# A change to a kernel

A Trainium2 kernel in raw Bass. Each change is traced through the code before it is run; then its result is given, and at the end why.

## The inputs

From the reference program:

~~~python
kernel_name = 'mk_gnn_preln_d2_gnn_r32_623a99'
~~~

The reference program's inputs, by name, type and shape:

~~~text
x: float32 [3125, 64]
src: int32 [103125]
dst: int32 [103125]
edge_attr_64: float32 [103125, 64]
edge_weight: float32 [103125]
L0_gnn_We1: float32 [192, 64]
L0_gnn_be1: float32 [64]
L0_gnn_We2: float32 [64, 64]
L0_gnn_be2: float32 [64]
L0_gnn_We3: float32 [64, 64]
L0_gnn_be3: float32 [64]
L0_gnn_Wn1: float32 [128, 64]
L0_gnn_bn1: float32 [64]
L0_gnn_Wn2: float32 [64, 64]
L0_gnn_bn2: float32 [64]
L0_gnn_Wn3: float32 [64, 64]
L0_gnn_bn3: float32 [64]
L1_gnn_var_u: float32 [64, 8]
L1_gnn_var_c: float32 [8]
L1_gnn_var_w: float32 [8, 64, 64]
L1_gnn_var_b: float32 [64]
~~~

## The kernel

This version passes the check below. Parts that the changes do not touch are left out, as marked.

~~~python
from contextlib import ExitStack
import concourse.bass as bass
from concourse import mybir
F32 = mybir.dt.float32
I32 = mybir.dt.int32
BF16 = mybir.dt.bfloat16
ALU = mybir.AluOpType
ACT = mybir.ActivationFunctionType
AX_X = mybir.AxisListType.X
N = 3125
E = 103125
D = 64
M = 8
P = 125
NB = N // P
NT = E // P
TG = 3
NG = NT // TG
GE = TG * P
PAIRS = NG // 2
TRASH = N
LANES = 128
ROWS = N + 2 * P
IC = 75
NIC = NT // IC
DC = D + 1
ZC = M * D
RB = 4
TURNS = NG // RB
WG = 16
WM = WG * M
PARTS = 3
WP = WG * PARTS
ROUND = 1.5 * 2.0 ** 23
CB = 4
NCH = -(-NB // CB)
CW = CB * P
OB = 7
NOC = -(-NB // OB)
EPS = 1e-5
KEY = 4096.0
LL = 64
HV = D + M
HW = HV + 2 * LL
SHIFTS = TURNS - 2
EP = E // P
def chunk_blocks(c):
    return range(c * CB, min(NB, c * CB + CB))
def chunk_cols(c):
    return c * CW, min(N, c * CW + CW)
def out_blocks(c):
    return c * OB, min(NB, c * OB + OB)
def build_gnn(nc, a, out):
    tA = nc.dram_tensor("table_src", (N, D), F32, kind="Internal").ap()
    tB = nc.dram_tensor("table_dst", (N, D), F32, kind="Internal").ap()
    tU = nc.dram_tensor("table_logit_src", (N, M), F32, kind="Internal").ap()
    tB3 = nc.dram_tensor("table_dst_parts", (N * PARTS, D), BF16, kind="Internal").ap()
    tU3 = nc.dram_tensor("table_logit_src_parts", (N * PARTS, M), BF16, kind="Internal").ap()
    tV = nc.dram_tensor("table_logit_dst", (N, M), F32, kind="Internal").ap()
    tZ = nc.dram_tensor("table_value_dst", (N * M, D), F32, kind="Internal").ap()
    tZrow = tZ.rearrange("(n m) f -> n (m f)", m=M)
    tH = nc.dram_tensor("table_node_and_list", (N, HW), F32, kind="Internal").ap()
    tE = nc.dram_tensor("keys_and_weights", (2 * (E + LL),), F32, kind="Internal").ap()
    tE1 = tE.rearrange("(r c) -> r c", c=1)
    tK = nc.dram_tensor("keys", (E + EP,), F32, kind="Internal").ap()
    sum0 = [nc.dram_tensor(f"sum0_{q}", (ROWS, DC), F32, kind="Internal").ap() for q in range(TG)]
    sum1 = [nc.dram_tensor(f"sum1_{q}", (ROWS, D), F32, kind="Internal").ap() for q in range(TG)]
    with ExitStack() as ctx:
        def sb(name, shape, dt=F32):
            return ctx.enter_context(nc.sbuf_tensor(name, shape, dt))
        def sem(name):
            return ctx.enter_context(nc.semaphore(name))
        bank = [ctx.enter_context(nc.psum_tensor(f"bank{k}", [128, 512], F32)) for k in range(8)]
        ident = sb("ident", [128, 128])
        tri = sb("tri", [P, P])
        ones = sb("ones", [P, P])
        trash = sb("trash", [P, 1])
        w_ab = sb("w_ab", [DC, 2 * D])
        w_ex = sb("w_ex", [128, D])
        w2 = sb("w2", [DC, D])
        w3 = sb("w3", [DC, D])
        wn1h = sb("wn1h", [DC, D])
        wn1a = sb("wn1a", [D, D])
        wn2 = sb("wn2", [DC, D])
        wn3 = sb("wn3", [DC, D])
        w_z = sb("w_z", [DC, M, D])
        w_u = sb("w_u", [DC, 2 * M])
        vb = sb("vb", [P, D])
        eps_col = sb("eps_col", [P, 1])
        iota_g = sb("iota_g", [P, WG])
        part = sb("part", [WP, 1])
        node_of = sb("node_of", [WP, 1])
        no_key = sb("no_key", [1, EP])
        src_i = sb("src_i", [P, NT + RB * TG], I32)
        dst_i = sb("dst_i", [P, NT + RB * TG], I32)
        src_f = sb("src_f", [P, NT])
        dst_f = sb("dst_f", [P, NT])
        wgt = sb("wgt", [P, NT])
        key_back = sb("key_back", [P, NT])
        base_g = sb("base_g", [P, NG])
        base_p = sb("base_p", [WP, NG])
        rel_g = sb("rel_g", [P, NT])
        first_of = sb("first_of", [1, NG], I32)
        span = sb("span", [P, 4])
        flag = sb("flag", [1, 8])
        flag_i = sb("flag_i", [1, 2], I32)
        deg = sb("deg", [P, 2, NB])
        deg_up = sb("deg_up", [P, 2, NB])
        start_i = sb("start_i", [LANES, NB], I32)
        pairs = sb("pairs", [P, SHIFTS + 1])
        proof = sb("proof", [P, 4])
        x = sb("x", [P, NB, D])
        h = sb("h", [P, NB, D])
        hv = sb("hv", [P, NB, HV])
        st = sb("st", [P, 4, NB])
        hT = sb("hT", [DC, N])
        sT = sb("sT", [DC, N])
        nT2 = sb("nT2", [DC, N])
        ab = sb("ab", [P, NB, 2 * D])
        sm = sb("sm", [LANES, TG, NB, DC])
        urow = sb("urow", [P, NB, M])
        sq = ab[:, :, 0:D]
        yT = sT[0:D, :]
        smf = sm[:].rearrange("p q b f -> p (q b f)")
        raw = smf[0:IC, 0:3 * NIC * P].rearrange("p (k c e) -> p k c e", k=3, e=P)
        rawi = ab[0:IC].rearrange("p b f -> p (b f)")[:, 0:2 * NIC * P].bitcast(I32).rearrange(
            "p (k c e) -> p k c e", k=2, e=P)
        KS = smf[0:P, 0:EP + SHIFTS]
        KQ = smf[0:P, EP + SHIFTS:2 * EP + SHIFTS]
        lists = smf[:, 0:NB * 2 * LL].rearrange("p (b f) -> p b f", b=NB)
        X = sb("X", [128, RB, TG, 2 * D])
        XT = sb("XT", [128, RB, GE])
        H1 = sb("H1", [DC, RB, GE])
        H2 = sb("H2", [P, RB, TG, DC])
        KBT = sb("KBT", [WP, RB, GE], I32)
        OT = sb("OT", [WP, RB, GE], BF16)
        BW = sb("BW", [WP, RB, D], BF16)
        OE = sb("OE", [P, RB, TG, WG])
        slot_s = sb("slot_s", [LANES, RB, TG], I32)
        G = sb("G", [LANES, RB, TG, HW])
        UW = sb("UW", [WP, RB, M], BF16)
        EQW = sb("EQW", [P, TG, 2, LL])
        found = sb("found", [P, NT, 2])
        Q = sb("Q", [P, 2, TG, M, WG])
        R = sb("R", [DC, M, RB, WG])
        L = sb("L", [P, RB, TG, M])
        EX = sb("EX", [P, RB, TG, M])
        r4 = sb("r4", [P, 5, TG])
        g_list = G[0:P, :, :, HV:HW].rearrange("p j q (k t) -> p j q k t", t=2)
        Y = sb("Y", [P, 2, TG, D])
        KB = sb("KB", [P, 2, GE], I32)
        S = sb("S", [P, 2, TG, P])
        SL = sb("SL", [P, TG, P])
        dd = sb("dd", [P, 4, TG])
        C = sb("C", [P, 2, TG, DC])
        slot_d = sb("slot_d", [P, 2, TG], I32)
        slot_c = sb("slot_c", [P, 2, TG], I32)
        U = sb("U", [P, 2, TG, M])
        V = sb("V", [P, 2, TG, M])
        Z = sb("Z", [P, 2, TG, ZC])
# ... lines 161 to 171 left out
        x_in = sem("x_in")
        const_ready = sem("const_ready")
        pool_memset = sem("pool_memset")
        dve_step = sem("dve_step")
# ... lines 176 to 211 left out
        g_gather = [sem(f"g_gather{j}") for j in range(RB)]
        f_T, f_XT, f_OT, f_h1, f_H1, f_h2, f_H2, f_OE, f_seg, f_acc, f_KQ = (
            sem(f"f_{n}") for n in ("T", "XT", "OT", "h1", "H1", "h2", "H2", "OE", "seg", "acc", "KQ"))
        u_OT, u_U, u_log, u_max, u_L, u_EX, u_EQ, u_EW, u_found, u_sum, u_den, u_rec, u_scale, u_head, u_OH = (
# ... lines 216 to 230 left out
        FIRST = 4
        HALVES = (("'", range(FIRST)), ('"', range(FIRST, NCH)))
        def blocks_in(chunks):
            return chunk_blocks(chunks[0])[0], chunk_blocks(chunks[-1])[-1] + 1
        class Steps:
            def __init__(self):
                self.n, self.at = 0, {}
            def add(self, *names):
                for name in names:
                    self.n += 1
                    self.at[name] = self.n
        dv, ac, pe_ = Steps(), Steps(), Steps()
        LN = ("mean", "xc", "sq", "var", "rstd", "norm", "relu")
# ... lines 244 to 263 left out
                    *(("x1", c) for c in (k - 2,) if c >= 0))
        for half, chunks in HALVES:
            pe_.add(*(("h'T", c) for c in chunks), ("u", half))
        def done_dve(eng, name):
            eng.wait_ge(dve_step, dv.at[name])
        def done_act(eng, name):
            eng.wait_ge(act_step, ac.at[name])
        def done_pe(eng, name):
            eng.wait_ge(pe_step, pe_.at[name])
        DEPTH = 6
        DEPTH1 = 2 * RB + 1
        def over_groups(eng, body, depth=DEPTH):
            for s in range(2 * RB):
                body(s // RB, s % RB)
            with eng.Fori(2, TURNS) as t:
                for j in range(RB):
                    body(t, j)
            for s in range(TURNS * RB, NG + depth):
                body(s // RB, s % RB)
        def back(step, t, j, k):
            jk = (j - k) % RB
            tk = t + (j - k - jk) // RB
            if not isinstance(t, int) or 0 <= RB * tk + jk < NG:
                step(tk, jk)
        def done(eng, counter, t, j, k=0):
            g = RB * t + j - k
            if not isinstance(t, int) or g >= 0:
                eng.wait_ge(counter, g + 1)
        def turns_done(eng, counter, t, j):
            if not isinstance(t, int) or t > 0:
                eng.wait_ge(counter, t)
        def load_flag(eng):
            eng.wait_ge(flag_ready, 1)
            return eng.value_load(flag_i[0:1, 0:1], min_val=0, max_val=1)
        def load_proof(eng):
            eng.wait_ge(proof_ready, 1)
            return eng.value_load(flag_i[0:1, 1:2], min_val=0, max_val=1)
        edge_in = a["edge_attr_64"]
        nodes = "(b p) f -> p b f"
        CONSTS = 17
        WIN_SPAN = []
        WL = 19
        block = ctx.enter_context(nc.Block())
        @block.sync
        def _(sp):
            sp.dma_start(rawi[:, 0], a["src"].rearrange("(c q p) -> q c p", q=IC, p=P)).then_inc(idx_in, 16)
            sp.dma_start(rawi[:, 1], a["dst"].rearrange("(c q p) -> q c p", q=IC, p=P)).then_inc(idx_in, 16)
            sp.dma_start(raw[:, 2], a["edge_weight"].rearrange("(c q p) -> q c p", q=IC, p=P)).then_inc(idx_in, 16)
            sp.dma_start(x[:], a["x"].rearrange(nodes, p=P)).then_inc(x_in, 16)
            We1 = a["L0_gnn_We1"]
            loads = [
                (w_ex[0:D, :], We1[0:D, :]),
                (w_ab[0:D, 0:D], We1[D:2 * D, :]),
                (w_ab[0:D, D:2 * D], We1[2 * D:3 * D, :]),
                (w_ab[D:DC, 0:D], a["L0_gnn_be1"].unsqueeze(0)),
                (w2[0:D, :], a["L0_gnn_We2"]), (w2[D:DC, :], a["L0_gnn_be2"].unsqueeze(0)),
                (w3[0:D, :], a["L0_gnn_We3"]), (w3[D:DC, :], a["L0_gnn_be3"].unsqueeze(0)),
                (wn1h[0:D, :], a["L0_gnn_Wn1"][0:D, :]), (wn1h[D:DC, :], a["L0_gnn_bn1"].unsqueeze(0)),
                (wn1a[:], a["L0_gnn_Wn1"][D:2 * D, :]),
                (wn2[0:D, :], a["L0_gnn_Wn2"]), (wn2[D:DC, :], a["L0_gnn_bn2"].unsqueeze(0)),
                (wn3[0:D, :], a["L0_gnn_Wn3"]), (wn3[D:DC, :], a["L0_gnn_bn3"].unsqueeze(0)),
                (w_z[0:D], a["L1_gnn_var_w"].rearrange("m c d -> c m d")),
                (w_u[0:D, M:2 * M], a["L1_gnn_var_u"]), (w_u[D:DC, M:2 * M], a["L1_gnn_var_c"].unsqueeze(0)),
                (vb[:], a["L1_gnn_var_b"].partition_broadcast(P)),
            ]
            sp.wait_ge(pool_memset, 1)
            for dst, src in loads:
                sp.dma_start(dst, src).then_inc(weights_in, 16)
            done_act(sp, ("ab", NCH - 1))
            sp.dma_start(tA.rearrange(nodes, p=P), ab[:, :, 0:D]).then_inc(tA_out, 16)
            flag_ = load_flag(sp)
            with sp.If(flag_):
                def rows0w(t, j):
                    g = RB * t + j
                    done(sp, f_T, t, j, RB)
                    sp.dma_start(X[0:P, j, :, 0:D], edge_in[bass.ds(g * GE, GE), :].rearrange("(q p) f -> p q f", p=P)
                                 ).then_inc(x_load[j], 16)
                    done(sp, f_OT, t, j, RB)
                    sp.sem_inc(sp_go, 1)
# ... lines 343 to 351 left out
                sp.wait_ge(b_out, 16)
                over_groups(sp, lambda t, j: back(rows0w, t, j, 0))
            with sp.Else():
                sp.dma_start(tB.rearrange(nodes, p=P), ab[:, :, D:2 * D]).then_inc(table_out, 16)
# ... lines 356 to 358 left out
                def rows0(i, j):
                    g = 2 * i + j
                    sp.wait_ge(pe_g[0], g * PE0 + P0_T)
                    sp.wait_ge(dve_g[0], g * DVE0 + D0_S)
                    sp.dma_start(X[0:P, j, :, 0:D], edge_in[bass.ds(g * GE, GE), :].rearrange("(q p) f -> p q f", p=P)
                                 ).then_inc(rows_in[0][j], 16)
                    sp.dma_start(KB[:, j, :], a["dst"][bass.ds(g * GE, GE)].partition_broadcast(P)
                                 ).then_inc(rows_in[0][j], 16)
# ... lines 367 to 383 left out
            def rows1w(t, j):
                g = RB * t + j
                done(sp, u_OT, t, j, RB)
                sp.sem_inc(sp_go, 1)
                sp.dma_start(KBT[:, j, :], a["dst"][bass.ds(g * GE, GE)].partition_broadcast(WP)
                             ).then_inc(kbt_load[1][j], 16)
                done(sp, u_U, t, j, RB)
                sp.sem_inc(sp_go, 1)
                first = sp.value_load(first_of[0:1, bass.ds(g, 1)], min_val=0, max_val=N - WG)
                sp.dma_start(UW[:, j, :], tU3[bass.ds(first * PARTS, WP), :]).then_inc(uw_load[j], 16)
            sp.wait_ge(u_out, 16)
            over_groups(sp, lambda t, j: back(rows1w, t, j, 0))
            proof_ = load_proof(sp)
            with sp.If(proof_):
# ... lines 398 to 407 left out
                def rows1(i, j):
                    g = 2 * i + j
                    sp.wait_ge(dve_g[1], g * DVE1 + D1_S)
                    sp.dma_start(KB[:, j, :], a["src"][bass.ds(g * GE, GE)].partition_broadcast(P)
                                 ).then_inc(rows_in[1][j], 16)
                with sp.Fori(0, PAIRS) as i:
                    rows1(i, 0)
                    rows1(i, 1)
                rows1(PAIRS, 0)
                for q in range(TG):
                    sp.wait_ge(scat[1][q], 16 * NG)
                for q in range(TG):
                    sp.dma_start(sm[0:P, q, :, 0:D], sum1[q][0:N, :].rearrange(nodes, p=P)).then_inc(sums1_in, 16)
            for c in range(NOC):
                b0, b1 = out_blocks(c)
                sp.wait_ge(y_ready, c + 1)
                sp.dma_start(out[b0 * P:b1 * P, :].rearrange(nodes, p=P), h[:, b0:b1, :]).then_inc(y_out, 16)
            sp.wait_ge(y_out, 16 * NOC)
        @block.gpsimd
        def _(pool):
            pool.memset(w_ab[:], 0.0)
            pool.memset(w_u[:], 0.0).then_inc(pool_memset, 1)
            pool.memset(ident[:], 0.0).then_inc(const_ready, 1)
            pool.wait_ge(const_ready, 1)
            pool.affine_select(out=ident[:], in_=ident[:], compare_op=ALU.not_equal, fill=1.0, base=0,
                               pattern=[[-1, 128]], channel_multiplier=1).then_inc(const_ready, 1)
            pool.wait_ge(const_ready, 2)
            pool.memset(tri[:], 1.0).then_inc(const_ready, 1)
            pool.wait_ge(const_ready, 3)
            pool.affine_select(out=tri[:], in_=tri[:], compare_op=ALU.is_gt, fill=0.0, base=0,
                               pattern=[[-1, P]], channel_multiplier=1).then_inc(const_ready, 1)
            pool.iota(trash[:], [[0, 1]], base=TRASH, channel_multiplier=1,
                      allow_small_or_imprecise_dtypes=True).then_inc(const_ready, 1)
            pool.iota(part[:], [[0, 1]], base=0, channel_multiplier=1,
                      allow_small_or_imprecise_dtypes=True).then_inc(const_ready, 1)
            pool.iota(iota_g[:], [[1, WG]], base=0, channel_multiplier=0,
                      allow_small_or_imprecise_dtypes=True).then_inc(const_ready, 1)
            for n, (what, value) in enumerate((
                    (slot_s[:], 0), (start_i[:], 0),
                    (hT[D:DC, :], 1.0), (H1[D:DC, :, :], 1.0), (H2[:, :, :, D:DC], 1.0),
                    (src_i[:, NT:], 0), (sT[:], 0.0), (nT2[D:DC, :], 1.0),
                    (w_z[D:DC], 0.0), (R[:], 0.0))):
                pool.wait_ge(const_ready, CONSTS - 10 + n)
                pool.memset(what, value).then_inc(const_ready, 1)
            def gathers0w(t, j):
                done(pool, slots_ready[0], t, j)
                pool.sem_inc(pool_go, 1)
                for q in range(TG):
                    pool.indirect_dma_start(X[:, j, q, D:2 * D], None, tA,
                                            bass.IndirectOffsetOnAxis(ap=slot_s[:, j, q:q + 1], axis=0)
                                            ).then_inc(gat_a[0][j], 16)
            def gathers1w(t, j):
                done(pool, slots_ready[1], t, j)
                pool.sem_inc(pool_go, 1)
                for q in range(TG):
                    pool.indirect_dma_start(G[:, j, q, :], None, tH,
                                            bass.IndirectOffsetOnAxis(ap=slot_s[:, j, q:q + 1], axis=0)
                                            ).then_inc(g_gather[j], 16)
            def gathers(l, i, j):
                g = 2 * i + j
                pool.wait_ge((slots_ready[0], slots_g)[l], g + 1)
                pool.sem_inc(pool_go, 1)
                for q in range(TG):
                    to_a = X[0:P, j, q, D:2 * D] if l == 0 else U[:, j, q, :]
                    to_b = Y[:, j, q, :] if l == 0 else Z[:, j, q, :]
                    pool.indirect_dma_start(to_a, None, tA if l == 0 else tU,
                                            bass.IndirectOffsetOnAxis(ap=slot_s[0:P, j, q:q + 1], axis=0)
                                            ).then_inc(gat_a[l][j], 16)
                    pool.indirect_dma_start(to_b, None, tB if l == 0 else tZrow,
                                            bass.IndirectOffsetOnAxis(ap=slot_d[:, j, q:q + 1], axis=0)
                                            ).then_inc(gat_b[l][j], 16)
                    if l == 1:
                        pool.indirect_dma_start(V[:, j, q, :], None, tV,
                                                bass.IndirectOffsetOnAxis(ap=slot_d[:, j, q:q + 1], axis=0)
                                                ).then_inc(gat_b[1][j], 16)
            def scatters(l, i, j):
                g = 2 * i + j
                for q in range(TG):
                    pool.wait_ge(scat[l][q], 16 * g)
                    pool.sem_inc(retired[l], 1)
                pool.wait_ge(dve_g[l], g * (DVE0, DVE1)[l] + (D0_C, D1_C)[l] + 2 * (DVE0, DVE1)[l])
                pool.sem_inc(pool_go, 1)
                for q in range(TG):
                    pool.indirect_dma_start((sum0, sum1)[l][q],
                                            bass.IndirectOffsetOnAxis(ap=slot_c[:, j, q:q + 1], axis=0),
                                            C[:, j, q, 0:(DC, D)[l]], None, compute_op=ALU.add
                                            ).then_inc(scat[l][q], 16)
            def by_pairs(l):
                gathers(l, 0, 0)
                with pool.Fori(0, PAIRS) as i:
                    gathers(l, i, 1)
                    scatters(l, i, 0)
                    gathers(l, i + 1, 0)
                    scatters(l, i, 1)
                scatters(l, PAIRS, 0)
            pool.wait_ge(tA_out, 16)
            flag_ = load_flag(pool)
            with pool.If(flag_):
                over_groups(pool, lambda t, j: back(gathers0w, t, j, 0))
            with pool.Else():
                pool.wait_ge(keys_out, 64)
# ... lines 509 to 522 left out
            pool.wait_ge(hv_out, 32)
            over_groups(pool, lambda t, j: back(gathers1w, t, j, 0))
            proof_ = load_proof(pool)
            with pool.If(proof_):
# ... lines 527 to 536 left out
        def _(act):
            def norm_std(t, b0, b1):
                done_dve(act, ("var", t))
                act.activation(st[:, 2, b0:b1], st[:, 1, b0:b1], ACT.Sqrt, bias=eps_col[:, 0:1], scale=1.0 / D
                               ).then_inc(act_step, 1)
            def slots(l, i, j):
                g = 2 * i + j
                act.copy(slot_s[0:P, j, :], src_i[:, bass.ds(g * TG, TG)])
                act.copy(slot_d[:, j, :], dst_i[:, bass.ds(g * TG, TG)]).then_inc((slots_ready[0], slots_g)[l], 1)
# ... lines 546 to 559 left out
            def group0(i, j):
                g = 2 * i + j
                act.wait_ge(pe_g[0], (g + 2) * PE0 + P0_T)
                act.copy(XT[:, j, :], bank[j % 2][:, 0:GE]).then_inc(act_g[0], 1)
                slots(0, i + 1, j)
                act.wait_ge(pe_g[0], (g + 2) * PE0 + P0_H1)
                act.activation(H1[0:D, j, :], bank[2 + j % 2][0:D, 0:GE], ACT.Relu).then_inc(act_g[0], 1)
                act.wait_ge(pe_g[0], (g + 2) * PE0 + P0_H2)
                act.activation(H2[:, j, :, 0:D], bank[4 + j % 2][0:P, 0:TG * D].rearrange("p (q f) -> p q f", q=TG),
                               ACT.Relu).then_inc(act_g[0], 1)
            act.wait_ge(const_ready, CONSTS)
            done_dve(act, ("turned_f", 5))
            act.sem_inc(act_g[0], 2 * ACT0)
            act.sem_inc(act_g[1], 2 * ACT1)
            def edge_keys():
                act.wait_ge(keys_ready, 1)
                act.copy(key_w[:, :, :, 0], key_raw)
                act.copy(key_w[:, :, :, 1], raw[:, 2]).then_inc(keys_split, 1)
                act.wait_ge(keys_split, 1)
                act.dma_start(tE[0:2 * E].rearrange("(c q p t) -> q c p t", q=IC, p=P, t=2), key_w
                              ).then_inc(keys_out, 16)
                act.dma_start(tK[0:E].rearrange("(c q p) -> q c p", q=IC, p=P), key_raw).then_inc(keys_out, 16)
                act.dma_start(tE[2 * E:].unsqueeze(0), no_key[:, 0:2 * LL]).then_inc(keys_out, 16)
                act.dma_start(tK[E:].unsqueeze(0), no_key[:]).then_inc(keys_out, 16)
            def slots_w(l, t, j):
                act.copy(slot_s[0:P, j, :], src_i[:, bass.ds((RB * t + j) * TG, TG)]).then_inc(slots_ready[l], 1)
            def turned_w(t, j):
                done(act, f_T, t, j)
                done(act, f_h1, t, j, RB)
                act.copy(XT[:, j, :], bank[j % 2][:, 0:GE]).then_inc(f_XT, 1)
                slots_w(0, t + 1, j)
            def hidden1_w(t, j):
                done(act, f_h1, t, j)
                done(act, f_h2, t, j, RB)
                act.activation(H1[0:D, j, :], bank[2 + j % 2][0:D, 0:GE], ACT.Relu).then_inc(f_H1, 1)
            def hidden2_w(t, j):
                done(act, f_h2, t, j)
                done(act, f_seg, t, j, RB)
                act.activation(H2[:, j, :, 0:D], bank[4 + j % 2][0:P, 0:TG * D].rearrange("p (q f) -> p q f", q=TG),
                               ACT.Relu).then_inc(f_H2, 1)
            def body0w(t, j):
                back(turned_w, t, j, 0)
                back(hidden1_w, t, j, 1)
                back(hidden2_w, t, j, 2)
                if isinstance(t, int) and (t, j) == (1, 0):
                    act.wait_ge(keys_out, 64)
                    act.dma_start(KS[:, 0:EP], tK[0:E].rearrange("(p i) -> p i", p=P)).then_inc(keys_in, 16)
                    act.dma_start(KS[:, EP:], tK[EP:EP + E].rearrange("(p i) -> p i", p=P)[:, 0:SHIFTS]
                                  ).then_inc(keys_in, 16)
# ... lines 609 to 614 left out
            with act.Else():
# ... lines 616 to 627 left out
                act.sem_inc(sT_ready, 1)
            def hidden(s, to, from_, c):
                lo, hi = chunk_cols(c)
                done_pe(act, (s, c))
                act.activation(to[0:D, lo:hi], bank[from_ + c % 2][0:D, 0:hi - lo], ACT.Relu).then_inc(act_step, 1)
            for k in range(NCH + 1):
                if k < NCH:
# ... lines 635 to 643 left out
            def group1(i, j):
                g = 2 * i + j
                act.wait_ge(dve_g[1], (g + 2) * DVE1 + D1_SUB)
                act.activation(EX[:, j], L[:, j], ACT.Exp).then_inc(act_g[1], 1)
                act.wait_ge(pe_g[1], (g + 2) * PE1 + P1_C)
                slots(1, i + 1, j)
            def exps_w(t, j):
                done(act, u_L, t, j)
                act.activation(EX[:, j], L[:, j], ACT.Exp).then_inc(u_EX, 1)
            def neighbours_w(t, j):
                done(act, u_agg, t, j)
                slots_w(1, t + 1, j)
                turns_done(act, u_y, t, j)
                act.copy(R[0:D, :, j, :], bank[2 + j % 2][0:D, 0:WM].rearrange("c (m n) -> c m n", m=M)
                         ).then_inc(u_R, 1)
            def body1w(t, j):
                back(exps_w, t, j, 1)
                back(neighbours_w, t, j, 2)
# ... lines 662 to 680 left out
        def _(dve):
            def step(ins):
                ins.then_inc(dve_step, 1)
            windows = [0]
            def win(ins):
                windows[0] += 1
                ins.then_inc(win_dve, 1)
                dve.wait_ge(win_dve, windows[0])
            def layer_norm(t, b0, b1, to):
                xs, hs, sqs = x[:, b0:b1, :], h[:, b0:b1, :], sq[:, b0:b1, :]
                step(dve.tensor_reduce(st[:, 0, b0:b1], xs, AX_X, ALU.add))
# ... lines 692 to 702 left out
                done_dve(dve, ("norm", t))
                step(dve.tensor_scalar(to, hs, 0.0, None, ALU.max))
            dve.memset(eps_col[:], EPS)
            dve.memset(no_key[:], -1.0)
# ... lines 707 to 714 left out
            step(dve.tensor_scalar(w_u[0:D, 0:M], w_u[0:D, M:2 * M], -1.0, None, ALU.mult))
            dve.wait_ge(const_ready, 2)
            step(dve.tensor_copy(w_ex[D:2 * D, :], ident[D:2 * D, D:2 * D]))
            for k in range(6):
# ... lines 719 to 729 left out
            win(dve.tensor_copy(first_of[:], base_g[0:1, :]))
            dve.wait_ge(const_ready, 7)
            win(dve.tensor_scalar(node_of[:], part[:], 1.0 / PARTS, -1.0 / PARTS, ALU.mult, ALU.add))
            win(dve.tensor_scalar(node_of[:], node_of[:], ROUND, None, ALU.add))
# ... lines 734 to 753 left out
            dve.sem_inc(dve_g[1], 2 * DVE1)
            dve.wait_ge(const_ready, CONSTS)
            def equal_rows(l, i, j, keys):
                g = 2 * i + j
# ... lines 758 to 776 left out
            def group0(i, j):
                g = 2 * i + j
                base = (g + 2) * DVE0
                equal_rows(0, i, j, dst_f)
                dve.wait_ge(gat_a[0][j], (i + 1) * 16 * TG)
                dve.wait_ge(gat_b[0][j], (i + 1) * 16 * TG)
                dve.tensor_tensor(X[0:P, j, :, D:2 * D], X[0:P, j, :, D:2 * D], Y[:, j], ALU.add).then_inc(dve_g[0], 1)
                dve.wait_ge(pe_g[0], (g + 2) * PE0 + P0_C)
                dve.tensor_copy(C[:, j], bank[6 + j % 2][0:P, 0:TG * DC].rearrange("p (q f) -> p q f", q=TG)
                                ).then_inc(dve_g[0], 1)
            def window_t(l, t, j):
                dve.wait_ge(kbt_load[l][j], (t + 1) * 16)
                done(dve, (f_h1, u_U)[l], t, j, RB)
                dve.tensor_scalar(OT[:, j, :], KBT[:, j, :], base_p[:, bass.ds(RB * t + j, 1)], None,
                                  ALU.is_equal).then_inc((f_OT, u_OT)[l], 1)
            def window_e(t, j):
                done(dve, f_seg, t, j, RB)
                dve.tensor_tensor(OE[:, j], iota_g[:].unsqueeze(1).to_broadcast([P, TG, WG]),
                                  rel_g[:, bass.ds((RB * t + j) * TG, TG)].unsqueeze(2).to_broadcast([P, TG, WG]),
                                  ALU.is_equal).then_inc(f_OE, 1)
            def add_window(t, j):
                done(dve, f_seg, t, j)
                done(dve, f_acc, t, j, 1)
                first = dve.value_load(first_of[0:1, bass.ds(RB * t + j, 1)], min_val=0, max_val=N - WG)
                to = sT[:, bass.ds(first, WG)]
                dve.tensor_tensor(to, to, bank[6 + j % 2][0:DC, 0:WG], ALU.add).then_inc(f_acc, 1)
            def same_keys(t):
                dve.tensor_tensor(KQ, KS[:, 0:EP], KS[:, bass.ds(t - 1, EP)], ALU.is_equal).then_inc(f_KQ, 1)
            def count_same(t):
                dve.wait_ge(f_KQ, t - 1)
                dve.tensor_reduce(pairs[:, bass.ds(t - 1, 1)], KQ, AX_X, ALU.add)
            def body0w(t, j):
                back(lambda t, j: window_t(0, t, j), t, j, 0)
                if not isinstance(t, int) and j == 1:
                    same_keys(t)
                back(window_e, t, j, 2)
                if not isinstance(t, int) and j == 1:
                    count_same(t)
                back(add_window, t, j, 3)
            flag_ = load_flag(dve)
            with dve.If(flag_):
# ... lines 818 to 830 left out
                for s in range(TURNS * RB, NG + DEPTH):
                    body0w(s // RB, s % RB)
                dve.wait_ge(f_acc, NG)
                dve.sem_inc(sT_ready, 1)
            with dve.Else():
# ... lines 836 to 844 left out
            def on_deg(ins):
                degs[0] += 1
                ins.then_inc(deg_dve, 1)
                dve.wait_ge(deg_dve, degs[0])
# ... lines 849 to 866 left out
            def copy_logits(half, b0, b1):
                done_pe(dve, ("u", half))
                step(dve.tensor_copy(hv[:, b0:b1, D:HV], logits_of[:, b0:b1, 0:M]))
                step(dve.tensor_copy(urow[:, b0:b1, :], logits_of[:, b0:b1, M:2 * M]))
# ... lines 871 to 911 left out
            def split_u(ins, n):
                ins.then_inc(u_split, 1)
                if n < 2 * PARTS - 1:
                    dve.wait_ge(u_split, n)
# ... lines 916 to 922 left out
            def edge_cols(what, t, j):
                return what[:, bass.ds((RB * t + j) * TG, TG)]
            def reverse_edges(t, j):
                dve.wait_ge(g_gather[j], (t + 1) * 16 * TG)
                dve.tensor_tensor(EQW[:, :, 0, :], g_list[:, j, :, :, 0],
                                  edge_cols(key_back, t, j).unsqueeze(2).to_broadcast([P, TG, LL]),
                                  ALU.is_equal).then_inc(u_EQ, 1)
            def reverse_weights(t, j):
                done(dve, u_EQ, t, j)
                dve.tensor_tensor(EQW[:, :, 1, :], EQW[:, :, 0, :], g_list[:, j, :, :, 1], ALU.mult).then_inc(u_EW, 1)
            def reverse_sums(t, j):
                done(dve, u_EW, t, j)
                dve.tensor_reduce(found[:, bass.ds((RB * t + j) * TG, TG), :], EQW[:], AX_X, ALU.add
                                  ).then_inc(u_found, 1)
            def logits(t, j):
                done(dve, u_U, t, j)
                dve.tensor_tensor(L[:, j], G[0:P, j, :, D:HV], bank[4 + j % 2][0:P, 0:TG * M].rearrange(
                    "p (q m) -> p q m", q=TG), ALU.add).then_inc(u_log, 1)
            def logits_max(t, j):
                done(dve, u_log, t, j)
                dve.tensor_reduce(r4[:, 0], L[:, j], AX_X, ALU.max).then_inc(u_max, 1)
            def logits_less_max(t, j):
                done(dve, u_max, t, j)
                dve.tensor_tensor(L[:, j], L[:, j], r4[:, 0].unsqueeze(2).to_broadcast([P, TG, M]),
                                  ALU.subtract).then_inc(u_L, 1)
            def exp_sums(t, j):
                done(dve, u_EX, t, j)
                dve.tensor_reduce(r4[:, 1], EX[:, j], AX_X, ALU.add).then_inc(u_sum, 1)
            def denominators(t, j):
                done(dve, u_sum, t, j)
                dve.scalar_tensor_tensor(out=r4[:, 2], in0=edge_cols(found, t, j)[:, :, 0], scalar=1.0, in1=r4[:, 1],
                                         op0=ALU.max, op1=ALU.mult).then_inc(u_den, 1)
            def inverses(t, j):
                done(dve, u_den, t, j)
                dve.reciprocal(r4[:, 3], r4[:, 2]).then_inc(u_rec, 1)
            def edge_scales(t, j):
                done(dve, u_rec, t, j)
                dve.tensor_tensor(r4[:, 4], r4[:, 3], edge_cols(found, t, j)[:, :, 1], ALU.mult).then_inc(u_scale, 1)
            def head_weights(t, j):
                done(dve, u_scale, t, j)
                dve.tensor_tensor(EX[:, j], EX[:, j], r4[:, 4].unsqueeze(2).to_broadcast([P, TG, M]),
                                  ALU.mult).then_inc(u_head, 1)
            def window_places(t, j):
                dve.tensor_tensor(OE[:, j], iota_g[:].unsqueeze(1).to_broadcast([P, TG, WG]),
                                  edge_cols(rel_g, t, j).unsqueeze(2).to_broadcast([P, TG, WG]),
                                  ALU.is_equal).then_inc(u_OH, 1)
            def window_weights(t, j):
                done(dve, u_head, t, j)
                done(dve, u_OH, t, j)
                done(dve, u_agg, t, j, 2)
                dve.tensor_tensor(Q[:, j % 2], OE[:, j].unsqueeze(2).to_broadcast([P, TG, M, WG]),
                                  EX[:, j].unsqueeze(3).to_broadcast([P, TG, M, WG]), ALU.mult).then_inc(u_Q, 1)
            def add_outputs(t, j):
                dve.wait_ge(u_y, t + 1)
                done(dve, u_acc, t, j, 1)
                first = dve.value_load(first_of[0:1, bass.ds(RB * t + j, 1)], min_val=0, max_val=N - WG)
                to = yT[:, bass.ds(first, WG)]
                dve.tensor_tensor(to, to, bank[6][0:D, j * WG:(j + 1) * WG], ALU.add).then_inc(u_acc, 1)
            proofs = [0]
            def on_proof(ins):
                proofs[0] += 1
                ins.then_inc(proof_dve, 1)
                dve.wait_ge(proof_dve, proofs[0])
            def body1w(t, j):
                back(exp_sums, t, j, 2)
                back(lambda t, j: window_t(1, t, j), t, j, 0)
                back(denominators, t, j, 2)
                back(reverse_edges, t, j, 1)
                back(inverses, t, j, 2)
                back(logits, t, j, 1)
                back(edge_scales, t, j, 2)
                back(reverse_weights, t, j, 1)
                back(head_weights, t, j, 2)
                back(logits_max, t, j, 1)
                back(window_places, t, j, 2)
                back(logits_less_max, t, j, 1)
                back(window_weights, t, j, 2)
                back(reverse_sums, t, j, 1)
                back(add_outputs, t, j, 2 * RB)
            dve.wait_ge(yT_zero, 1)
            over_groups(dve, body1w, DEPTH1)
            dve.wait_ge(u_found, NG)
            on_proof(dve.tensor_reduce(proof[:, 2:3], found[:, :, 0], AX_X, ALU.add))
            on_proof(dve.scalar_tensor_tensor(out=proof[:, 0:1], in0=proof[:, 3:4], scalar=-2.0, in1=proof[:, 2:3],
                                              op0=ALU.mult, op1=ALU.add))
            dve.wait_ge(proof_pe, 1)
            on_proof(dve.tensor_scalar(flag[:, 2:3], bank[0][0:1, 0:1], float(E), None, ALU.is_equal))
            on_proof(dve.tensor_scalar(flag[:, 3:4], bank[0][0:1, 1:2], 0.0, None, ALU.is_le))
            on_proof(dve.tensor_tensor(flag[:, 4:5], flag[:, 2:3], flag[:, 3:4], ALU.mult))
            on_proof(dve.tensor_tensor(flag[:, 5:6], flag[:, 4:5], flag[:, 1:2], ALU.mult))
            dve.wait_ge(u_acc, NG)
            dve.tensor_copy(flag_i[:, 1:2], flag[:, 5:6]).then_inc(proof_ready, 1)
            done_dve(dve, "xb")
            proof_ = load_proof(dve)
            with dve.If(proof_):
                for c in range(NOC):
                    b0, b1 = out_blocks(c)
                    dve.wait_ge(y_pe, c + 1)
                    dve.tensor_tensor(h[:, b0:b1, :], x[:, b0:b1, :], bank[1 + c][0:P, 0:(b1 - b0) * D].rearrange(
                        "p (b f) -> p b f", f=D), ALU.add).then_inc(y_ready, 1)
            with dve.Else():
                with dve.Fori(0, PAIRS) as i:
                    group1(i, 0)
                    group1(i, 1)
                group1(PAIRS, 0)
                dve.wait_ge(sums1_in, 16 * TG)
                dve.tensor_tensor(h[:], sm[0:P, 0, :, 0:D], sm[0:P, 1, :, 0:D], ALU.add).then_inc(sum1_dve, 1)
                dve.wait_ge(sum1_dve, 1)
                dve.tensor_tensor(h[:], h[:], sm[0:P, 2, :, 0:D], ALU.add).then_inc(sum1_dve, 1)
                dve.wait_ge(sum1_dve, 2)
                dve.tensor_tensor(h[:], h[:], x[:], ALU.add).then_inc(sum1_dve, 1)
                dve.wait_ge(sum1_dve, 3)
                dve.sem_inc(y_ready, NOC)
        @block.tensor
        def _(pe):
            def turn_nodes(name, chunks, of):
                for c in chunks:
                    if c >= 2:
                        done_act(pe, (name, c - 2))
                    for n, b in enumerate(chunk_blocks(c)):
                        last = pe.transpose(bank[c % 2][0:D, n * P:(n + 1) * P], of[:, b, 0:D], ident[0:P, 0:P])
                    last.then_inc(pe_step, 1)
            pe.wait_ge(const_ready, 2)
            done_dve(pe, "rawf")
            for k in range(6):
# ... lines 1048 to 1054 left out
            pe.wait_ge(win_dve, 1)
            pe.matmul(bank[2][0:P, 0:NG], ones[0:1, :], dst_f[0:1, 0:NT:TG], start=True, stop=True).then_inc(win_pe, 1)
            pe.wait_ge(const_ready, CONSTS)
            pe.wait_ge(weights_in, 16 * WL)
            done_act(pe, ("hT", NCH - 1))
            for c in range(NCH):
                if c >= 2:
                    done_act(pe, ("ab", c - 2))
                for n, b in enumerate(chunk_blocks(c)):
                    last = pe.matmul(bank[c % 2][0:P, n * 2 * D:(n + 1) * 2 * D], hT[:, b * P:(b + 1) * P], w_ab[:],
                                     start=True, stop=True)
                last.then_inc(pe_step, 1)
            pe.transpose(bank[5][0:D, 0:DC], w3[:], ident[0:DC, 0:DC]).then_inc(pe_step, 1)
            done_act(pe, "w3T")
            pe.matmul(bank[6][0:DC, 0:D], XT[0:D, 0, 0:DC], wn1a[:], start=True, stop=True).then_inc(pe_step, 1)
            pe.wait_ge(win_dve, WIN_SPAN[0])
            pe.transpose(bank[4][0:1, 0:P], span[:, 0:1], ident[0:P, 0:P]).then_inc(win_pe, 1)
            done_act(pe, "w3n")
            pe.sem_inc(pe_g[0], 2 * PE0)
            pe.sem_inc(pe_g[1], 2 * PE1)
            def group0(i, j):
                g = 2 * i + j
                pe.wait_ge(rows_in[0][j], (i + 1) * 32)
                pe.wait_ge(dve_g[0], (g + 2) * DVE0 + D0_SUM)
                for q in range(TG):
                    last = pe.transpose(bank[j % 2][:, q * P:(q + 1) * P], X[0:P, j, q, :], ident[0:P, 0:P])
                last.then_inc(pe_g[0], 1)
                pe.wait_ge(act_g[0], (g + 2) * ACT0 + A0_XT)
                pe.matmul(bank[2 + j % 2][0:D, 0:GE], w_ex[:], XT[:, j, :], start=True, stop=True).then_inc(pe_g[0], 1)
                pe.wait_ge(act_g[0], (g + 2) * ACT0 + A0_H1)
                for q in range(TG):
                    last = pe.matmul(bank[4 + j % 2][0:P, q * D:(q + 1) * D], H1[:, j, q * P:(q + 1) * P], w2[:],
                                     start=True, stop=True)
                last.then_inc(pe_g[0], 1)
                pe.wait_ge(act_g[0], (g + 2) * ACT0 + A0_H2)
                for q in range(TG):
                    last = pe.matmul(bank[6 + j % 2][0:P, q * DC:(q + 1) * DC], S[:, j, q, :], H2[:, j, q, :],
                                     start=True, stop=True)
                last.then_inc(pe_g[0], 1)
            def turn_w(t, j):
                pe.wait_ge(x_load[j], (t + 1) * 16)
                pe.wait_ge(gat_a[0][j], (t + 1) * 16 * TG)
                done(pe, f_XT, t, j, 2)
                for q in range(TG):
                    last = pe.transpose(bank[j % 2][:, q * P:(q + 1) * P], X[0:P, j, q, :], ident[0:P, 0:P])
                last.then_inc(f_T, 1)
            def layer1_w(t, j):
                done(pe, f_OT, t, j)
                pe.wait_ge(bw_load[j], (t + 1) * 16)
                done(pe, f_XT, t, j)
                done(pe, f_H1, t, j, 2)
                pe.matmul(bank[2 + j % 2][0:D, 0:GE], w_ex[:], XT[:, j, :], start=True, stop=False)
                pe.matmul(bank[2 + j % 2][0:D, 0:GE], BW[:, j, :], OT[:, j, :], start=False, stop=True
                          ).then_inc(f_h1, 1)
            def layer2_w(t, j):
                done(pe, f_H1, t, j)
                done(pe, f_H2, t, j, 2)
                for q in range(TG):
                    last = pe.matmul(bank[4 + j % 2][0:P, q * D:(q + 1) * D], H1[:, j, q * P:(q + 1) * P], w2[:],
                                     start=True, stop=True)
                last.then_inc(f_h2, 1)
            def segment_w(t, j):
                done(pe, f_H2, t, j)
                done(pe, f_OE, t, j)
                done(pe, f_acc, t, j, 2)
                for q in range(TG):
                    last = pe.matmul(bank[6 + j % 2][0:DC, 0:WG], H2[:, j, q, :], OE[:, j, q, :],
                                     start=(q == 0), stop=(q == TG - 1))
                last.then_inc(f_seg, 1)
            def body0w(t, j):
                back(turn_w, t, j, 0)
                back(layer1_w, t, j, 1)
                back(layer2_w, t, j, 2)
                back(segment_w, t, j, 3)
            flag_ = load_flag(pe)
            with pe.If(flag_):
                over_groups(pe, body0w)
            with pe.Else():
                with pe.Fori(0, PAIRS) as i:
                    group0(i, 0)
                    group0(i, 1)
                group0(PAIRS, 0)
                pe.wait_ge(sum_dve, 2)
                for c in range(NCH):
                    if c >= 2:
                        pe.wait_ge(sum_act, c - 1)
                    for n, b in enumerate(chunk_blocks(c)):
                        last = pe.transpose(bank[c % 2][0:DC, n * P:(n + 1) * P], sm[0:P, 0, b, :], ident[0:P, 0:P])
                    last.then_inc(sum_pe, 1)
            def degrees():
                for b in range(NB):
                    last = pe.matmul(bank[7][0:P, b:b + 1], sT[:, b * P:(b + 1) * P], ident[0:DC, D:DC],
                                     start=True, stop=True)
                last.then_inc(deg_pe, 1)
            def degree_sums():
                pe.wait_ge(deg_dve, 1)
                pe.matmul(bank[7][0:P, NB:2 * NB], tri[:], deg[:, 0, :], start=True, stop=True)
                pe.matmul(bank[7][0:P, 2 * NB:3 * NB], ones[:], deg[:, 0, :], start=True, stop=True
                          ).then_inc(deg_pe, 1)
            pe.wait_ge(sT_ready, 1)
            for k in range(NCH + 2):
                if k < NCH:
                    c, (lo, hi) = k, chunk_cols(k)
                    if c >= 2:
                        done_act(pe, ("g1", c - 2))
                    pe.matmul(bank[c % 2][0:D, 0:hi - lo], wn1h[:], hT[:, lo:hi], start=True, stop=False)
                    pe.matmul(bank[c % 2][0:D, 0:hi - lo], w3[:], sT[:, lo:hi], start=False, stop=True
                              ).then_inc(pe_step, 1)
                if k == 0:
                    degrees()
                if k == 1:
                    degree_sums()
                if 1 <= k <= NCH:
                    c, (lo, hi) = k - 1, chunk_cols(k - 1)
                    done_act(pe, ("g1", c))
                    if c >= 2:
                        done_act(pe, ("g2", c - 2))
                    pe.matmul(bank[2 + c % 2][0:D, 0:hi - lo], wn2[:], hT[:, lo:hi], start=True, stop=True
                              ).then_inc(pe_step, 1)
                if k >= 2:
# ... lines 1175 to 1178 left out
                    for n, b in enumerate(chunk_blocks(c)):
                        last = pe.matmul(bank[4 + c % 2][0:P, n * D:(n + 1) * D], nT2[:, b * P:(b + 1) * P], wn3[:],
                                         start=True, stop=True)
                    last.then_inc(pe_step, 1)
            for half, chunks in HALVES:
# ... lines 1184 to 1186 left out
                for b in range(*blocks_in(chunks)):
                    last = pe.matmul(bank[6][0:P, b * 2 * M:(b + 1) * 2 * M], hT[:, b * P:(b + 1) * P], w_u[:],
                                     start=True, stop=True)
                last.then_inc(pe_step, 1)
            def group1(i, j):
                g = 2 * i + j
                pe.wait_ge(dve_g[1], (g + 2) * DVE1 + D1_Z)
                for q in range(TG):
                    for m in range(M):
                        last = pe.matmul(bank[6 + j % 2][0:P, q * D:(q + 1) * D], S[:, j, q, :],
                                         Z[:, j, q, m * D:(m + 1) * D], start=(m == 0), stop=(m == M - 1))
                last.then_inc(pe_g[1], 1)
            def logits_w(t, j):
                done(pe, u_OT, t, j)
                pe.wait_ge(uw_load[j], (t + 1) * 16)
                done(pe, u_log, t, j, 2)
                for q in range(TG):
                    last = pe.matmul(bank[4 + j % 2][0:P, q * M:(q + 1) * M], OT[:, j, q * P:(q + 1) * P],
                                     UW[:, j, :], start=True, stop=True)
                last.then_inc(u_U, 1)
            def aggregate_w(t, j):
                done(pe, u_Q, t, j)
                done(pe, u_R, t, j, 2)
                for q in range(TG):
                    last = pe.matmul(bank[2 + j % 2][0:D, 0:WM], G[0:P, j, q, 0:D],
                                     Q[:, j % 2, q].rearrange("p m n -> p (m n)"), start=(q == 0), stop=(q == TG - 1))
                last.then_inc(u_agg, 1)
            def outputs_w(t, j):
                if j < RB - 1 and not (isinstance(t, int) and RB * t + j == NG - 1):
                    return
                done(pe, u_R, t, j)
                if not isinstance(t, int) or t > 0:
                    pe.wait_ge(u_acc, RB * t)
                for m in range(M):
                    last = pe.matmul(bank[6][0:D, 0:RB * WG], w_z[:, m, :], R[:, m].rearrange("c j n -> c (j n)"),
                                     start=(m == 0), stop=(m == M - 1))
                last.then_inc(u_y, 1)
            def body1w(t, j):
                back(logits_w, t, j, 0)
                back(outputs_w, t, j, 3)
                back(aggregate_w, t, j, 2)
            over_groups(pe, body1w, DEPTH1)
            pe.wait_ge(proof_dve, 2)
            pe.matmul(bank[0][0:1, 0:2], ones[:, 0:1], proof[:, 0:2], start=True, stop=True).then_inc(proof_pe, 1)
            proof_ = load_proof(pe)
            with pe.If(proof_):
# ... lines 1233 to 1238 left out
            with pe.Else():
                for b in range(NB):
                    if b >= 2:
                        pe.wait_ge(z_act, b - 1)
                    pe.matmul(bank[2 + b % 2][0:P, :], hT[0:D, b * P:(b + 1) * P],
                              w_z[0:D].rearrange("c m d -> c (m d)"), start=True, stop=True).then_inc(z_pe, 1)
                with pe.Fori(0, PAIRS) as i:
                    group1(i, 0)
                    group1(i, 1)
                group1(PAIRS, 0)
NAMES = ["x", "src", "dst", "edge_attr_64", "edge_weight", "L0_gnn_We1", "L0_gnn_be1", "L0_gnn_We2", "L0_gnn_be2",
         "L0_gnn_We3", "L0_gnn_be3", "L0_gnn_Wn1", "L0_gnn_bn1", "L0_gnn_Wn2", "L0_gnn_bn2", "L0_gnn_Wn3",
         "L0_gnn_bn3", "L1_gnn_var_u", "L1_gnn_var_c", "L1_gnn_var_w", "L1_gnn_var_b"]
def kernel(**inputs):
# ... lines 1253 to 1258 left out
    for name in NAMES:
        v = _np.ascontiguousarray(inputs[name])
        arrays[f"in_{name}"] = v
        aps[name] = nc.dram_tensor(f"in_{name}", v.shape, _mybir.dt.from_np(v.dtype), kind="ExternalInput").ap()
    out = nc.dram_tensor("out_0", (N, D), _mybir.dt.float32, kind="ExternalOutput").ap()
# ... lines 1264 to 1267 left out
~~~

## The check

Each version is built for the chip and then run in the instruction-level simulator with its race detector on. The run must end, and the outputs must be finite and agree with the reference within bounds. A version can fail by a data race, a semaphore race, a deadlock, NaN or inf, wrong values, a read of memory that it has not written, or a refusal by the build. The simulator fills memory that was never written with NaN and refuses most reads of bytes that still belong to an earlier tile.

## Change 1, to the kernel above

~~~diff
--- before.py
+++ after.py
@@ -109,6 +109,7 @@
         start_i = sb("start_i", [LANES, NB], I32)
         pairs = sb("pairs", [P, SHIFTS + 1])
         proof = sb("proof", [P, 4])
+        filler = sb("filler", [128, 384], BF16)
         x = sb("x", [P, NB, D])
         h = sb("h", [P, NB, D])
         hv = sb("hv", [P, NB, HV])
@@ -300,7 +301,7 @@
             return eng.value_load(flag_i[0:1, 1:2], min_val=0, max_val=1)
         edge_in = a["edge_attr_64"]
         nodes = "(b p) f -> p b f"
-        CONSTS = 17
+        CONSTS = 18
         WIN_SPAN = []
         WL = 19
         block = ctx.enter_context(nc.Block())
@@ -446,8 +447,8 @@
                     (slot_s[:], 0), (start_i[:], 0),
                     (hT[D:DC, :], 1.0), (H1[D:DC, :, :], 1.0), (H2[:, :, :, D:DC], 1.0),
                     (src_i[:, NT:], 0), (sT[:], 0.0), (nT2[D:DC, :], 1.0),
-                    (w_z[D:DC], 0.0), (R[:], 0.0))):
-                pool.wait_ge(const_ready, CONSTS - 10 + n)
+                    (w_z[D:DC], 0.0), (R[:], 0.0), (filler[:], 1.0))):
+                pool.wait_ge(const_ready, CONSTS - 11 + n)
                 pool.memset(what, value).then_inc(const_ready, 1)
             def gathers0w(t, j):
                 done(pool, slots_ready[0], t, j)
@@ -984,21 +985,21 @@
                 ins.then_inc(proof_dve, 1)
                 dve.wait_ge(proof_dve, proofs[0])
             def body1w(t, j):
+                back(lambda t, j: window_t(1, t, j), t, j, 0)
+                back(window_places, t, j, 2)
+                back(add_outputs, t, j, 2 * RB)
                 back(exp_sums, t, j, 2)
-                back(lambda t, j: window_t(1, t, j), t, j, 0)
                 back(denominators, t, j, 2)
+                back(inverses, t, j, 2)
+                back(edge_scales, t, j, 2)
+                back(head_weights, t, j, 2)
+                back(window_weights, t, j, 2)
                 back(reverse_edges, t, j, 1)
-                back(inverses, t, j, 2)
                 back(logits, t, j, 1)
-                back(edge_scales, t, j, 2)
                 back(reverse_weights, t, j, 1)
-                back(head_weights, t, j, 2)
                 back(logits_max, t, j, 1)
-                back(window_places, t, j, 2)
+                back(reverse_sums, t, j, 1)
                 back(logits_less_max, t, j, 1)
-                back(window_weights, t, j, 2)
-                back(reverse_sums, t, j, 1)
-                back(add_outputs, t, j, 2 * RB)
             dve.wait_ge(yT_zero, 1)
             over_groups(dve, body1w, DEPTH1)
             dve.wait_ge(u_found, NG)
@@ -1091,32 +1092,38 @@
                     last = pe.matmul(bank[6 + j % 2][0:P, q * DC:(q + 1) * DC], S[:, j, q, :], H2[:, j, q, :],
                                      start=True, stop=True)
                 last.then_inc(pe_g[0], 1)
+            def fill(to):
+                pe.matmul(to[:, 0:384], filler[:, 0:128], filler[:], start=True, stop=True)
             def turn_w(t, j):
+                done(pe, f_XT, t, j, 2)
+                fill(bank[j % 2])
                 pe.wait_ge(x_load[j], (t + 1) * 16)
                 pe.wait_ge(gat_a[0][j], (t + 1) * 16 * TG)
-                done(pe, f_XT, t, j, 2)
                 for q in range(TG):
                     last = pe.transpose(bank[j % 2][:, q * P:(q + 1) * P], X[0:P, j, q, :], ident[0:P, 0:P])
                 last.then_inc(f_T, 1)
             def layer1_w(t, j):
+                done(pe, f_H1, t, j, 2)
+                fill(bank[2 + j % 2])
                 done(pe, f_OT, t, j)
                 pe.wait_ge(bw_load[j], (t + 1) * 16)
                 done(pe, f_XT, t, j)
-                done(pe, f_H1, t, j, 2)
                 pe.matmul(bank[2 + j % 2][0:D, 0:GE], w_ex[:], XT[:, j, :], start=True, stop=False)
                 pe.matmul(bank[2 + j % 2][0:D, 0:GE], BW[:, j, :], OT[:, j, :], start=False, stop=True
                           ).then_inc(f_h1, 1)
             def layer2_w(t, j):
+                done(pe, f_H2, t, j, 2)
+                fill(bank[4 + j % 2])
                 done(pe, f_H1, t, j)
-                done(pe, f_H2, t, j, 2)
                 for q in range(TG):
                     last = pe.matmul(bank[4 + j % 2][0:P, q * D:(q + 1) * D], H1[:, j, q * P:(q + 1) * P], w2[:],
                                      start=True, stop=True)
                 last.then_inc(f_h2, 1)
             def segment_w(t, j):
+                done(pe, f_acc, t, j, 2)
+                fill(bank[6 + j % 2])
                 done(pe, f_H2, t, j)
                 done(pe, f_OE, t, j)
-                done(pe, f_acc, t, j, 2)
                 for q in range(TG):
                     last = pe.matmul(bank[6 + j % 2][0:DC, 0:WG], H2[:, j, q, :], OE[:, j, q, :],
                                      start=(q == 0), stop=(q == TG - 1))
~~~

### Trace

1. The hunks, in order.
   - `filler`, SBUF [128, 384] BF16, 768 bytes per partition, is new.
   - `CONSTS` goes from 17 to 18.
   - The Pool memset list gains `(filler[:], 1.0)`, and its wait base becomes `CONSTS - 11 + n`.
   - The DVE `body1w` order changes. It touches, among others, OT, G, L, EX, EQW, OE, Q, r4, `found`, yT, banks 4 to 6 and the `u_*` counters.
   - PE gains `fill(to)`, one matmul over [128, 0:384]. It is called in `turn_w` (banks 0/1), `layer1_w` (2/3), `layer2_w` (4/5) and `segment_w` (6/7), and the bank-free wait moves to the front of each.

2. Constant counting. The increments before the list are ident memset, ident select, tri memset, tri select and three iotas, which make 7. The old base was 17-10 = 7 and the new one is 18-11 = 7. The eleven entries wait for 7..17 and leave 18. The waits on `CONSTS` in ACT, DVE and PE are therefore met, and the fixed waits 2 and 7 keep their meaning.

3. Is `filler` written before PE reads it? Its memset is the eighteenth increment, and PE executes `pe.wait_ge(const_ready, CONSTS)` well before `load_flag(pe)`. All 128 rows and 384 columns are written with 1.0, so each product is the finite value 128.

4. Operand legality. Both inputs are BF16 in SBUF starting at partition 0, K = 128, M = 128, N = 384. The output is 384 fp32 columns, 1536 bytes, inside one 2 KiB bank.

5. Space. Constants and per-edge arrays through `proof` come to 36,900 bytes. `x` to `urow` adds 91,000, and `X` to `Z` adds 78,704, giving 206,604. With `filler` that is 207,372 against about 208 KiB (about 212,800), so about 5,400 remain before rounding. Lines 161 to 171 are left out and might declare more, so the total cannot be completed. No printed line exceeds the limit.

6. Does a fill overwrite a bank still being read in steady state? Take group g = 10.
   - `turn_w` waits `f_XT` >= 9, so ACT has copied group 8 out of bank 0.
   - `layer1_w` waits `f_H1` >= 9, whose relu read bank 2.
   - `layer2_w` waits `f_H2` >= 9 for bank 4.
   - `segment_w` waits `f_acc` >= 9, the DVE add from bank 6.

   Each of those is now ahead of `fill`, and each names the sole reader of that bank, so neither race nor collision arises. The last groups use the same formulas, and `back` drops steps with g >= 275.

7. Groups 0 and 1 have no such wait. What used the banks before?
   - Banks 0/1 held the `ab` products, read by ACT. PE passes `done_act(pe, "w3T")` and `done_act(pe, "w3n")`, whose PE sources follow all `ab` matmuls. The exact step list (244 to 263) is left out.
   - Banks 5 and 6 held the w3 work, covered by those same two waits.
   - Bank 2 held the window starts and bank 4 the span transpose. Both feed DVE work leading to the flag, and PE's `load_flag(pe)` waits for `flag_ready` first. Lines 719 to 729 are left out, so the last reader of bank 2 is not printed. In addition, `layer1_w` for group 0 comes after `turn_w` for 0 and 1, which wait for gathers issued behind the flag.

   Nothing printed leaves a read open.

8. Could a fill corrupt accumulation? The PSUM page of the Trainium skill says a start matmul clears the written bits of its whole bank in the quadrants it writes, and bits set elsewhere remain. Fill sets bits on all four quadrants. The real work follows with `start=True`: w_ex before BW, each layer2 q, and segment at q == 0. The transposes overwrite. A fill never falls between `start=True` and `stop=True` of a group, because each function emits it first. The later `degrees`, wn1h and logits matmuls also begin with start.

9. Are the fill and the real product ordered for a reader? Fill has no increment, but matmuls complete in issue order as the TensorE page says, so `f_T`, `f_h1`, `f_h2` and `f_seg` cover it. Leftover columns 375..383 and unused partitions have no reader under these steps.

10. DVE order at step g is now: window_t(g), places(g-2), add_outputs(g-8), exp_sums to window_weights(g-2), reverse_edges, logits, reverse_weights, logits_max, reverse_sums, less_max (g-1). Same-engine reads after writes need their semaphores.
    - denominators waits u_sum, inverses u_den, edge_scales u_rec, head_weights u_scale, and window_weights u_head and u_OH. Every producer is above its consumer.
    - reverse_weights waits u_EQ, reverse_sums u_EW, logits_max u_log, and less_max u_max. These are also in order.

11. `found` is read by denominators(g-2) with no u_found wait. Its writer reverse_sums(g-2) ran in the previous step, before exp_sums(g-2). Waiting for exp_sums' u_sum on the strict FIFO engine covers the earlier write.

12. Buffer reuse.
    - EQW has one copy: reverse_edges(g-1) follows reverse_sums(g-2) on DVE, and the wait for exp_sums' u_sum between them covers it.
    - EX slot of g-1 is rewritten by ACT after u_L of g-1, emitted last in step g, long after window_weights(g-5).
    - G slot is refilled after `neighbours_w` sees u_agg, which needs u_Q. Both DVE readers of G ran one step before that window_weights.
    - Q has `done(dve, u_agg, t, j, 2)`.

13. Does the early add_outputs close a cycle? PE at step 4t+6 runs logits_w(4t+6), then outputs_w for group 4t+3, which waits u_acc >= 4t. That comes from add_outputs(4t-1) at DVE step 4t+7. DVE step 4t+6 needs u_U(4t+5), u_EX(4t+4) and u_agg(4t+2), produced by PE step 4t+5, ACT step 4t+5 and PE step 4t+4, all ahead of the blocked wait. At DVE step 4t+7, window_t needs u_U(4t+3) and its load, then add_outputs needs u_y >= t, already given. PE goes on. With t = 2, u_acc reaches 8 at DVE step 15 while PE stands in step 14.

14. In the other direction, add_outputs(4t) at DVE step 4t+8 needs u_y = t+1 from PE step 4t+6. That needs u_R(4t+3), from u_Q(4t+3) at DVE step 4t+5. It is earlier, so the wait ends.

15. First and last trips. Integer steps 0..7 skip add_outputs. The Fori begins with t = 2, j = 0, giving group 0, u_y >= 1 and u_acc >= 0. PE outputs for turn 0 came at step 6 with no u_acc wait. At the tail, NG = 275: group 274 (t = 68, j = 2) triggers outputs_w at PE step 277, which needs u_acc >= 272. add_outputs(271) is at DVE step 279, and u_y >= 69 is needed only by group 272 at step 280. DEPTH1 = 9 runs steps to 283, and add_outputs(274) falls at 282.

16. Tail of step 15 in detail: DVE steps 277 to 279 need only u_agg and u_EX of groups up to 274. window_weights(274) is at step 276 and waits u_agg(272), PE step 274. No circular wait appears. The proof still waits u_found and u_acc at NG.

17. Weighing. The reorder keeps every producer above its consumer, and the fills sit behind the bank-free waits. The riskiest new access is the first `fill` into each bank, ordered by `done_act(pe, "w3n")` and `load_flag(pe)`. The second is the SBUF total, with left-out declarations. The forecast is that the check will be met.

Verdict before the run: it passes the check (chance of passing: 87 in 100).

### Result

The version passed the check. It also gave the right result on a Trainium2 chip.

## Why change 1 passed

A near version failed with a data race:

~~~text
PsumBankConflict: PSUM bank conflict (core 0): DVE READ(bank6) and the earlier PE WRITE(bank6) both use PSUM bank 6, partitions 0-31, and nothing orders them: the earlier instruction is PE instruction #145 and engine DVE is only synchronized with PE instructions through #129.
Prior Instruction I-4672 :  PE Matmult out=[dt.float32@bank6_set+128:[[512, 128], [1, 384]]] in=[dt.bfloat16@filler_set:[[384, 128], [1, 384]], dt.bfloat16@filler_set:[[384, 128], [1, 128]]] start_tensor_calc=True stop_tensor_calc=True tile_size=(128, 128) tile_position=(0, 0) 
[cut]
~~~

From that version to this one (the hunks that bear on the fault; one other is left out):

~~~diff
--- before.py
+++ after.py
@@ -1116,22 +1121,17 @@
                 last.then_inc(f_h2, 1)
             def segment_w(t, j):
+                done(pe, f_acc, t, j, 2)
+                fill(bank[6 + j % 2])
                 done(pe, f_H2, t, j)
                 done(pe, f_OE, t, j)
-                done(pe, f_acc, t, j, 2)
                 for q in range(TG):
                     last = pe.matmul(bank[6 + j % 2][0:DC, 0:WG], H2[:, j, q, :], OE[:, j, q, :],
                                      start=(q == 0), stop=(q == TG - 1))
                 last.then_inc(f_seg, 1)
-            def fill(j):
-                pe.matmul(bank[6 + j % 2][:, 128:512], filler[:, 0:128], filler[:], start=True, stop=True)
             def body0w(t, j):
                 back(turn_w, t, j, 0)
-                fill(j)
                 back(layer1_w, t, j, 1)
-                fill(j)
                 back(layer2_w, t, j, 2)
-                fill(j)
                 back(segment_w, t, j, 3)
-                fill(j)
             flag_ = load_flag(pe)
             with pe.If(flag_):
~~~

The place most likely to break is a filler matmul landing in a PSUM bank that another engine still reads. In `segment_w`, `done(pe, f_acc, t, j, 2)` now stands before `fill(bank[6 + j % 2])`. For group g, PE therefore waits until DVE's `add_window` of g-2, the last reader of that bank, has finished. The fill also precedes the matmul that raises `f_seg`, so `add_window` of g, which waits for `f_seg`, is ordered after it. `f_XT`, `f_H1` and `f_H2` do the same for banks 0 to 5.

The near version called `fill(j)` four times per step on `bank[6 + j % 2][:, 128:512]`, with no wait in `fill`. At step s that is the bank of group s-4. Its segment was issued at step s-1, while `segment_w` at step s waits only for the add of s-5. The message shows this: a PE write from `filler` at `bank6_set+128`, 384 columns, against a DVE read of bank 6. The reader is likely `add_window`; the message does not print its instruction. That read takes columns 0 to 15 and the write starts at 128, so no bytes overlap.

The deciding rule, from the message and the PSUM page, is that two engines on one bank and quadrant must be ordered whatever the columns. The page reports such collisions on the chip as an error with wrong data; the near version was not run there.

The trace in hindsight. The forecast was right. Step 6 decided it, with step 8 for the written bits, yet step 17 ranked the first fills as riskiest instead of the steady-state `f_acc` wait.

Step 16 is false: "need only u_agg and u_EX". At steps 277 to 279 only `add_outputs` of groups 269 to 271 runs, needing `u_y` >= 68 and the previous `u_acc`.

Step 12 is false: "Both DVE readers of G". There are three: `reverse_edges`, `reverse_weights` and `logits`.

Step 15 is false in "needed only by group 272": groups 273 and 274 also wait for `u_y` >= 69, and group 272 is only the first.

Step 9 is false for half the banks: "Leftover columns 375..383". Banks 4/5 keep 192..383 and banks 6/7 keep 16..383, unread.

Steps 5 and 7 rested on left-out lines. The run settles the space and shows no first-fill conflict in the simulator.

To carry over. When dummy matmuls are added to keep TensorE busy, check each one against the last reader of its whole PSUM bank, not its columns. In a bank and quadrant that another engine reads, it has to be ordered after that reader's last access, here by the same bank-free wait as the real product, placed before it, and before the next reader's access, here by being issued before the matmul whose increment that reader awaits.
